# A change to a kernel

A Trainium2 kernel in raw Bass. Each change is traced through the code before it is run; then its result is given, and at the end why.

## The inputs

From the reference program:

~~~python
kernel_name = 'mk_macaron_d2_jaxref_r8_87f0fd'
~~~

The reference program's inputs, by name, type and shape:

~~~text
L0_attn_x: float32 [8, 256, 128]
L0_attn_ocr_context: float32 [4, 256, 128]
L0_attn_Wq: float32 [128, 128]
L0_attn_bq: float32 [128]
L0_attn_Wk: float32 [128, 128]
L0_attn_bk: float32 [128]
L0_attn_Wv: float32 [128, 128]
L0_attn_bv: float32 [128]
L0_attn_Wo: float32 [128, 128]
L0_attn_bo: float32 [128]
L0_attn_ocr_bias: float32 [128]
L0_ffn_Win: float32 [128, 64]
L0_ffn_bin_: float32 [64]
L0_ffn_W1: float32 [64, 16]
L0_ffn_b1: float32 [64, 16]
L0_ffn_W2: float32 [64, 16]
L0_ffn_b2: float32 [64]
L0_ffn_Wout: float32 [64, 128]
L0_ffn_bout: float32 [128]
L1_attn_W_dq: float32 [64, 128]
L1_attn_W_uq: float32 [128, 64]
L1_attn_W_dkv: float32 [64, 128]
L1_attn_W_uk: float32 [128, 64]
L1_attn_W_uv: float32 [128, 64]
L1_attn_W_o: float32 [128, 128]
L1_ffn_w_gate: float32 [352, 128]
L1_ffn_w_up: float32 [352, 128]
L1_ffn_w_down: float32 [128, 352]
~~~

## The kernel

This version passes the check below. Parts that the changes do not touch are left out, as marked.

~~~python
import numpy as np
import concourse.bass as bass
from concourse import mybir
from contextlib import ExitStack
B, S, D = 8, 256, 128
P = 128
H, HD = 16, 8
NT = B * S // P
M, INNER = 64, 16
KVL, QL = 64, 64
FI = 352
BLK = 16
NPART = 3
NQK = NPART * NPART * HD
NST = NQK + NPART
EPS = 1e-5
BAND = 2
BAND_UNIT = 10.0
QSCALE = BAND_UNIT / HD ** 0.5
HH = H // 2
HA = 6
NEG = -1e30
ROUND = 1.5 * 2.0 ** 22
EXP_BITS = 0x7F800000
TIE_DOWN = 1.0 - 2.0 ** -22
STOP = 99
def build(nc, A, out_d):
    f32, bf16, i32 = mybir.dt.float32, mybir.dt.bfloat16, mybir.dt.int32
    ALU, ACT, AX = mybir.AluOpType, mybir.ActivationFunctionType, mybir.AxisListType
    ctx = ExitStack()
    sems = {}
    def sem(name):
        if name not in sems:
            sems[name] = ctx.enter_context(nc.semaphore(name))
        return sems[name]
    with ctx:
        def sb(name, shape, dt=f32):
            return ctx.enter_context(nc.sbuf_tensor(name, shape, dt))
        psum = ctx.enter_context(nc.psum_tensor("psum", [P, 8, 512], f32))
        bank = [psum[:, i] for i in range(8)]
        x = sb("x", [P, NT, D])
        ident = sb("ident", [P, P])
# ... lines 43 to 92 left out
        wdT = sb("wdT", [P, 3, D])
        def two(name, shape, dt=f32):
            return [sb(f"{name}{i}", shape, dt) for i in range(2)]
        stat = two("stat", [P, 4, 6])
        mv = two("mv", [P, 4, 2])
        carrier = sb("carrier", [P, 1])
        veps = two("veps", [P, 4])
        rstd = two("rstd", [P, 4])
        xn = two("xn", [P, 4, D])
        xT = two("xT", [D, 512])
        s_sb = two("s_sb", [P, 256])
        h_sb = two("h_sb", [P, INNER, 256])
        g_sb = two("g_sb", [P, 256])
        qk_f = [two("q_f", [D, 2, S]), two("k_f", [D, 2, S])]
        qk_r = [sb("q_r", [D, 2, S]), sb("k_r", [D, 2, S])]
        parts = [two("q_parts", [D, 2, NPART, S], bf16), two("k_parts", [D, 2, NPART, S], bf16)]
        q_dram = nc.dram_tensor("q_dram", (2, B, NPART, NPART, HD, H, S), bf16).ap()
        k_dram = nc.dram_tensor("k_dram", (2, B, NPART, HD, H, S), bf16).ap()
        v_all = sb("v_all", [P, NT, H, HD + 1])
        v_b = two("v_b", [P, 2, H, HD + 1])
        qst = [sb(f"qst{i}", [NST, HH, S], bf16) for i in range(4)]
        kst = [sb(f"kst{i}", [NST, HH, S], bf16) for i in range(4)]
        nm3 = two("nm3", [P, HH, 3])
        nm = two("nm", [P, HH, 2])
        nmr = sb("nmr", [P, HH * 2])
        nmb = sb("nmb", [P, NPART, HH * 2], bf16)
        nmp = two("nmp", [P, NPART, 32])
        nmT = two("nmT", [NPART * 32, P], bf16)
        pexp = [h_sb[0][:, 4 * i:4 * i + 4].rearrange("p (e a) c -> p e (a c)", e=2) for i in range(4)]
        rsum = sb("rsum", [P, 2, HH, 1])
        o_sb = two("o_sb", [P, 2, H, HD])
        oT = sb("oT", [D, 2, P])
        def quant_buffers(tag, width):
            return {k: sb(f"{tag}_{k}", [P, width]) for k in "vptq"} | \
                   {k: sb(f"{tag}_{k}", [P, width // BLK]) for k in ("am", "sc", "rr", "rs")}
        hbuf = quant_buffers("hb", 2 * FI)
        xbuf = quant_buffers("xb", 2 * D)
        fx_q = two("fx_q", [P, 2 * D])
        fxT = two("fxT", [D, 2 * P])
        sg = sb("sg", [P, 2, FI])
        hh = sb("hh", [P, 2, FI])
        hq = two("hq", [P, 2, FI])
        hT = two("hT", [P, 3, 2 * P])
        block = ctx.enter_context(nc.Block())
        def wait(eng, name, value):
            if isinstance(value, int) and value <= 0:
                return
            eng.wait_ge(sem(name), value)
        def skewed(eng, first, n, front, back):
            front(first, 0)
            front(first + 1, 1)
            back(first, 0)
            with eng.Fori(1, n // 2) as i:
                front(2 * i + first, 0)
                back(2 * i + (first - 1), 1)
                front(2 * i + (first + 1), 1)
                back(2 * i + first, 0)
            back(first + n - 1, 1)
        def nothing(u, par):
            pass
        def tiles(lo, n):
            return x[:, bass.ds(lo, n)]
# ... lines 155 to 173 left out
        def ln_pool(pool, nu, par, nt):
            pool.wait_ge(sem("ln_veps"), nu + 1)
            nc.gpsimd.tensor_tensor(rstd[par][:, 0:nt], veps[par][:, 0:nt], mhalf[:, 0:nt], ALU.pow).then_inc(sem("ln_rstd"), 1)
        def xT_pe(pe, nu, tu, par):
            pe.wait_ge(sem("ln_xn"), nu + 1)
            wait(pe, "xT_copied", tu)
            for t in range(4):
                last = nc.tensor.transpose(bank[0][:, t * P:(t + 1) * P], xn[par][:, t], ident[:])
            last.then_inc(sem("xT_ps"), 1)
            pe.wait_ge(sem("xT_copied"), tu + 1)
        def xT_act(act, tu, par, reader, count):
            act.wait_ge(sem("xT_ps"), tu + 1)
            wait(act, reader, count)
            nc.scalar.activation(xT[par][:], bank[0], ACT.Copy).then_inc(sem("xT_copied"), 1)
        def bias_pool(pool, lo, nt, bias, ready, value, done):
            pool.wait_ge(sem(ready), value)
            nc.gpsimd.tensor_tensor(tiles(lo, nt), tiles(lo, nt), bias[:].unsqueeze(1).to_broadcast([P, nt, D]), ALU.add).then_inc(sem(done), 1)
        def ffn_phase(inst, nu0, tu0, before):
            f0, NU = 4 * inst, 4
            nd = INNER - HA
            def pe_front(pe, u, par):
                xT_pe(pe, u + (nu0 - f0), u + (tu0 - f0), par)
                wait(pe, "f_s", u)
                nc.tensor.matmul(bank[1][0:M, 0:256], win[:], xT[par][:, 0:256], start=True, stop=True)
                nc.tensor.matmul(bank[1][M:P, 0:256], win[:], xT[par][:, 256:512], start=True, stop=True).then_inc(sem("f_sps"), 1)
# ... lines 199 to 214 left out
            def act_front(act, u, par):
                xT_act(act, u + (tu0 - f0), par, "f_sps", u - 1 if inst == 0 else u)
                act.wait_ge(sem("f_sps"), u + 1)
                wait(act, "f_gps", u - 1)
                wait(act, "f_hd", (u - 1) * nd)
                nc.scalar.activation(s_sb[par][:], bank[1][:, 0:256], ACT.Identity, bias=bin2[:, 0:1]).then_inc(sem("f_s"), 1)
                act.wait_ge(sem("f_s"), u + 1)
                for j in range(HA):
                    nc.scalar.activation(h_sb[par][:, j], s_sb[par][:], ACT.Relu, bias=b1[:, j:j + 1], scale=w1[:, j:j + 1]).then_inc(sem("f_ha"), 1)
            def act_back(act, u, par):
                act.wait_ge(sem("f_gps"), u + 1)
                wait(act, "f_ops", u - 1)
                nc.scalar.activation(g_sb[par][:], bank[2 + par][:, 0:256], ACT.Identity, bias=b2e[:, 0:1]).then_inc(sem("f_g"), 1)
            def dve_front(dve, u, par):
                lo = 4 * (u - f0)
                ln_dve(dve, u + (nu0 - f0), par, lo, 4, [("xT_ps", u + (tu0 - f0) - 1)])
                dve.wait_ge(sem("f_s"), u + 1)
                wait(dve, "f_gps", u - 1)
                for j in range(HA, INNER):
                    nc.vector.tensor_scalar(h_sb[par][:, j], s_sb[par][:], w1[:, j:j + 1], nb1[:, j:j + 1],
                                            ALU.mult, ALU.max).then_inc(sem("f_hd"), 1)
            def dve_back(dve, u, par):
                lo = 4 * (u - f0)
                dve.wait_ge(sem("f_ops"), u + 1)
                dve.wait_ge(sem("f_xb"), u + 1)
                xs = tiles(lo, 4).rearrange("p (a t) d -> p a (t d)", a=2)
                nc.vector.scalar_tensor_tensor(xs, psum[:, 4 + 2 * par:6 + 2 * par, 0:2 * P], 0.5, xs, ALU.mult, ALU.add).then_inc(sem("f_x"), 1)
            def pool_front(pool, u, par):
                ln_pool(pool, u + (nu0 - f0), par, 4)
                bias_pool(pool, 4 * (u - f0), 4, hbout, "ln_xn", u + (nu0 - f0) + 1, "f_xb")
            return dict(pe=(pe_front, pe_back), act=(act_front, act_back), dve=(dve_front, dve_back),
                        pool=(pool_front, None), first=f0, n=NU, before=before)
        NSAVE = (16 * 2 * NPART, 16 * 2)
        def proj_phase(inst, nu0, tu0, before):
            p0, l0 = 4 * inst, inst == 0
            wq, wk, wv = (wqT, wkT, wvT) if l0 else (wq1, wk1, wv1)
            def pe_front(pe, u, par):
                xT_pe(pe, u + (nu0 - p0), u + (tu0 - p0), par)
                wait(pe, "p_qf", u - 1)
                nc.tensor.matmul(bank[2 + par], wq[:], xT[par][:], start=True, stop=True).then_inc(sem("p_qps"), 1)
                wait(pe, "p_kf", u - 1)
                nc.tensor.matmul(bank[4 + par], wk[:], xT[par][:], start=True, stop=True).then_inc(sem("p_kps"), 1)
                wait(pe, "p_v", u)
                for t in range(4):
                    last = nc.tensor.matmul(bank[1][:, t * P:(t + 1) * P], xT[par][:, t * P:(t + 1) * P], wv[:], start=True, stop=True)
                last.then_inc(sem("p_vps"), 1)
            def act_front(act, u, par):
# ... lines 262 to 266 left out
                else:
                    nc.scalar.activation(qk_f[0][par][:], bank[2 + par], ACT.Copy).then_inc(sem("p_qf"), 1)
                act.wait_ge(sem("p_kps"), u + 1)
                wait(act, "p_kparts", u - 1)
                if l0:
                    nc.scalar.activation(qk_f[1][par][:], bank[4 + par], ACT.Identity, bias=bk[:, 0:1]).then_inc(sem("p_kf"), 1)
                else:
                    nc.scalar.activation(qk_f[1][par][:], bank[4 + par], ACT.Copy).then_inc(sem("p_kf"), 1)
            def saved(eng, which, tag, u, par):
                wait(eng, f"p_{tag}dram", NSAVE[which] * (u - 1))
            def sp_front(sp, u, par):
                sp.wait_ge(sem("p_qparts"), u + 1)
                sp.wait_ge(sem("p_kparts"), u + 1)
                wait(sp, "p_qdram", NSAVE[0] * u)
                wait(sp, "p_kdram", NSAVE[1] * u)
                for e in range(2):
                    el = bass.ds(2 * (u - p0) + e, 1)
                    for j in range(NPART):
                        sp.dma_start(q_dram[inst, el, :, j].rearrange("a i d h t -> (a d h) i t"), parts[0][par][:, e]).then_inc(sem("p_qdram"), 16)
                    sp.dma_start(k_dram[inst, el].rearrange("a j d h t -> (a d h) j t"), parts[1][par][:, e]).then_inc(sem("p_kdram"), 16)
            def split(eng, ops, u, par, which, tag):
                f, r = qk_f[which][par][:], qk_r[which][:]
                def part(k):
                    return parts[which][par][:, :, k]
                eng.wait_ge(sem(f"p_{tag}f"), u + 1)
                saved(eng, which, tag, u, par)
                ops.tensor_copy(part(0), f).then_inc(sem(f"p_{tag}1"), 1)
                eng.wait_ge(sem(f"p_{tag}1"), u + 1)
                wait(eng, f"p_{tag}parts", u)
                ops.tensor_tensor(r, f, part(0), ALU.subtract).then_inc(sem(f"p_{tag}r"), 1)
                eng.wait_ge(sem(f"p_{tag}r"), u + 1)
                ops.tensor_copy(part(1), r).then_inc(sem(f"p_{tag}2"), 1)
                eng.wait_ge(sem(f"p_{tag}2"), u + 1)
                ops.tensor_tensor(part(2), r, part(1), ALU.subtract).then_inc(sem(f"p_{tag}parts"), 1)
            def dve_front(dve, u, par):
                ln_dve(dve, u + (nu0 - p0), par, 4 * (u - p0), 4, [("xT_ps", u + (tu0 - p0) - 1)])
            def dve_back(dve, u, par):
                split(dve, nc.vector, u, par, 1, "k")
                dve.wait_ge(sem("p_vps"), u + 1)
                for t in range(4):
                    dst = v_all[:, bass.ds(4 * (u - p0) + t, 1), :, 0:HD].rearrange("p a h d -> p (a h) d")
                    src = bank[1][:, t * P:(t + 1) * P].rearrange("p (h d) -> p h d", h=H)
                    if l0:
                        last = nc.vector.tensor_tensor(dst, src, bv[:].rearrange("p (h d) -> p h d", h=H), ALU.add)
                    else:
                        last = nc.vector.tensor_copy(dst, src)
                last.then_inc(sem("p_v"), 1)
            def pool_front(pool, u, par):
                ln_pool(pool, u + (nu0 - p0), par, 4)
                if l0:
                    bias_pool(pool, 4 * (u - p0), 4, bo, "ln_xn", u + (nu0 - p0) + 1, "p_xb")
            def pool_back(pool, u, par):
                split(pool, nc.gpsimd, u, par, 0, "q")
            return dict(pe=(pe_front, None), act=(act_front, None), dve=(dve_front, dve_back),
                        pool=(pool_front, pool_back), sp=(sp_front, None), first=p0, n=4, before=before)
        PR = HH // 2
        NSTACK = 16 * (1 + NPART)
        NROW = 16 * NPART
        def attn_phase(inst, before):
            l0 = inst == 0
            q0 = 4 * inst
            b0 = 8 * inst
            def heads(slot):
                return HH * (slot % 2)
            def sp_stack(sp, qd, slot):
                bpar = slot // 2
                el = bass.ds(2 * (qd - q0) + bpar, 1)
                wait(sp, "a_pv", PR * 4 * qd + PR * (slot - 3))
                hs = slice(heads(slot), heads(slot) + HH)
                sp.dma_start(qst[slot][0:NQK], q_dram[inst, el, :, :, :, hs].rearrange("a i j d h t -> (a i j d) h t")).then_inc(sem(f"a_stack{slot}"), 16)
                for i in range(NPART):
                    r = slice(i * NPART * HD, (i + 1) * NPART * HD)
                    sp.dma_start(kst[slot][r], k_dram[inst, el, :, :, hs].rearrange("a j d h t -> (a j d) h t")).then_inc(sem(f"a_stack{slot}"), 16)
                if slot % 2 == 1:
                    sp.dma_start(v_b[bpar][:], v_all[:, bass.ds(4 * (qd - q0) + 2 * bpar, 2)]).then_inc(sem(f"a_vb{bpar}"), 16)
            def sp_rows(sp, qd, slot):
                sp.wait_ge(sem("a_nTc"), 4 * qd + (slot + 1))
                for i in range(NPART):
                    sp.dma_start(qst[slot][NQK + i:NQK + i + 1].rearrange("o h (t q) -> o h t q", q=P),
                                 nmT[slot % 2][32 * i:32 * i + 2 * HH, :]).then_inc(sem(f"a_row{slot}"), 16)
            def pe_scores(pe, qd, slot, p):
                if p == 0:
                    pe.wait_ge(sem(f"a_stack{slot}"), NSTACK * (qd + 1))
                for e in range(2):
                    h = 2 * p + e
                    wait(pe, "a_max", HH * 4 * qd + (HH * slot + h - 1))
                    ps = bank[e]
                    q, k = qst[slot][0:NQK, h], kst[slot][0:NQK, h]
                    if l0:
# ... lines 356 to 364 left out
            def pe_shifted(pe, qd, slot, p):
                if p == 0:
                    pe.wait_ge(sem(f"a_row{slot}"), NROW * (qd + 1))
                wait(pe, "a_exp", PR * 4 * qd + (PR * slot + p - 1))
                for e in range(2):
                    h = 2 * p + e
                    ps = bank[4 + 2 * (p % 2) + e]
                    q, k = qst[slot][:, h], kst[slot][:, h]
                    if l0:
                        nc.tensor.matmul(ps[:, 0:P + BAND], k[:, 0:P], q[:, 0:P + BAND], start=True, stop=False)
                        nc.tensor.matmul(ps[:, 0:P + BAND], identb[:], bandm[:], start=False, stop=True)
                        nc.tensor.matmul(ps[:, P + BAND:S], k[:, 0:P], q[:, P + BAND:S], start=True, stop=True)
                        nc.tensor.matmul(ps[:, S:S + P - BAND], k[:, P:S], q[:, 0:P - BAND], start=True, stop=True)
                        nc.tensor.matmul(ps[:, S + P - BAND:2 * S], k[:, P:S], q[:, P - BAND:S], start=True, stop=False)
                        last = nc.tensor.matmul(ps[:, S + P - BAND:2 * S], identb[:], bandm2[:], start=False, stop=True)
                    else:
                        nc.tensor.matmul(ps[:, 0:P], k[:, 0:P], q[:, 0:P], start=True, stop=False)
                        nc.tensor.matmul(ps[:, 0:P], identb[:], maskkq[:], start=False, stop=True)
                        nc.tensor.matmul(ps[:, P:S], k[:, 0:P], q[:, P:S], start=True, stop=True)
                        nc.tensor.matmul(ps[:, S:S + P], k[:, P:S], q[:, P:S], start=True, stop=False)
                        last = nc.tensor.matmul(ps[:, S:S + P], identb[:], maskkq[:], start=False, stop=True)
                last.then_inc(sem("a_t"), 1)
            def pe_values(pe, qd, slot, p):
                bpar = slot // 2
                if p == 0:
                    pe.wait_ge(sem(f"a_vb{bpar}"), 16 * (qd + 1))
                    wait(pe, "a_o", 4 * qd + slot)
                pe.wait_ge(sem("a_exp"), PR * 4 * qd + (PR * slot + p + 1))
                for e in range(2):
                    h = 2 * p + e
                    for qt in range(2):
                        out = bank[2][:, (qt * HH + h) * (HD + 1):(qt * HH + h + 1) * (HD + 1)]
                        v = v_b[bpar][:, :, heads(slot) + h]
                        if l0:
                            nc.tensor.matmul(out, pexp[p][:, e, qt * P:(qt + 1) * P], v[:, 0], start=True, stop=False)
                            last = nc.tensor.matmul(out, pexp[p][:, e, S + qt * P:S + (qt + 1) * P], v[:, 1], start=False, stop=True)
                        elif qt == 0:
                            last = nc.tensor.matmul(out, pexp[p][:, e, 0:P], v[:, 0], start=True, stop=True)
                        else:
                            nc.tensor.matmul(out, pexp[p][:, e, P:S], v[:, 0], start=True, stop=False)
                            last = nc.tensor.matmul(out, pexp[p][:, e, S:S + P], v[:, 1], start=False, stop=True)
                last.then_inc(sem("a_pv"), 1)
            def pe_maxT(pe, qd, slot):
                pe.wait_ge(sem("a_nmp"), 4 * qd + (slot + 1))
                wait(pe, "a_nTc", 4 * qd + slot)
                if l0 and slot % 2 == 1:
                    wait(pe, "a_y", (2 * qd + slot // 2) - 1)
                nc.tensor.transpose(bank[3][0:NPART * 32, 0:P], nmp[slot % 2][:].rearrange("p i r -> p (i r)"), ident[:]).then_inc(sem("a_nT"), 1)
            def pe_oT(pe, qd, bpar):
                pe.wait_ge(sem("a_o"), 4 * qd + (2 * bpar + 2))
                for qt in range(2):
                    last = nc.tensor.transpose(bank[3][:, qt * P:(qt + 1) * P], o_sb[bpar][:, qt].rearrange("p h d -> p (h d)"), ident[:])
                last.then_inc(sem("a_oT"), 1)
            def pe_y(pe, qd, bpar):
                pe.wait_ge(sem("a_oTc"), 2 * qd + (bpar + 1))
                for qt in range(2):
                    last = nc.tensor.matmul(bank[3][:, qt * P:(qt + 1) * P], oT[:, qt], woT[:], start=True, stop=True)
                last.then_inc(sem("a_yps"), 1)
            def act_exp(act, qd, slot, p):
                act.wait_ge(sem("a_t"), PR * 4 * qd + (PR * slot + p + 1))
                wait(act, "a_pv", PR * 4 * qd + (PR * (slot - 1) + p + 1))
                w = 2 * S if l0 else S + P
                scale = 1.0 / BAND_UNIT if l0 else 1.0 / HD ** 0.5
                nc.scalar.activation(pexp[p][:, :, 0:w], psum[:, 4 + 2 * (p % 2):6 + 2 * (p % 2), 0:w], ACT.Exp, scale=scale).then_inc(sem("a_exp"), 1)
            def act_maxT(act, qd, slot):
                act.wait_ge(sem("a_nT"), 4 * qd + (slot + 1))
                wait(act, f"a_row{(slot - 2) % 4}", NROW * (qd + (1 if slot >= 2 else 0)))
                nc.scalar.activation(nmT[slot % 2][:], bank[3][0:NPART * 32, 0:P], ACT.Copy).then_inc(sem("a_nTc"), 1)
            def act_oT(act, qd, bpar):
                act.wait_ge(sem("a_oT"), 2 * qd + (bpar + 1))
                wait(act, "a_yps", 2 * qd + bpar)
                nc.scalar.activation(oT[:].rearrange("d t q -> d (t q)"), bank[3][:, 0:2 * P], ACT.Copy).then_inc(sem("a_oTc"), 1)
            def dve_max(dve, qd, slot, p):
                for e in range(2):
                    h = 2 * p + e
                    dve.wait_ge(sem("a_s"), HH * 4 * qd + (HH * slot + h + 1))
                    if l0:
                        nc.vector.tensor_reduce(nm[slot % 2][:, h], bank[e].rearrange("p (t k) -> p t k", t=2), AX.X, ALU.max,
                                                negate=True).then_inc(sem("a_max"), 1)
                    else:
                        nc.vector.tensor_reduce(nm3[slot % 2][:, h], bank[e][:, 0:3 * P].rearrange("p (t k) -> p t k", t=3), AX.X, ALU.max,
                                                negate=True).then_inc(sem("a_max"), 1)
            def dve_split(dve, qd, slot):
                u = 4 * qd + slot
                dve.wait_ge(sem("a_max"), HH * 4 * qd + HH * (slot + 1))
                if not l0:
                    nc.vector.tensor_copy(nm[slot % 2][:, :, 0], nm3[slot % 2][:, :, 0])
                    nc.vector.tensor_tensor(nm[slot % 2][:, :, 1], nm3[slot % 2][:, :, 1], nm3[slot % 2][:, :, 2], ALU.min).then_inc(sem("a_nm"), 1)
                    dve.wait_ge(sem("a_nm"), u - (4 * q0 - 1))
                m = nm[slot % 2][:].rearrange("p h t -> p (h t)")
                nc.vector.tensor_copy(nmb[:, 0], m).then_inc(sem("a_n1"), 1)
                dve.wait_ge(sem("a_n1"), u + 1)
                nc.vector.tensor_tensor(nmr[:], m, nmb[:, 0], ALU.subtract).then_inc(sem("a_n2"), 1)
                dve.wait_ge(sem("a_n2"), u + 1)
                nc.vector.tensor_copy(nmb[:, 1], nmr[:]).then_inc(sem("a_n3"), 1)
                dve.wait_ge(sem("a_n3"), u + 1)
                nc.vector.tensor_tensor(nmb[:, 2], nmr[:], nmb[:, 1], ALU.subtract).then_inc(sem("a_n4"), 1)
                dve.wait_ge(sem("a_n4"), u + 1)
                wait(dve, "a_nT", u - 1)
                nc.vector.tensor_copy(nmp[slot % 2][:, :, 0:2 * HH], nmb[:]).then_inc(sem("a_nmp"), 1)
            def dve_norm(dve, qd, slot):
                u = 4 * qd + slot
                dve.wait_ge(sem("a_pv"), PR * 4 * qd + PR * (slot + 1))
                wait(dve, "a_o", u)
                ps = bank[2][:, 0:2 * HH * (HD + 1)].rearrange("p (t h d) -> p t h d", t=2, h=HH)
                nc.vector.reciprocal(rsum[:], ps[:, :, :, HD:HD + 1]).then_inc(sem("a_rs"), 1)
                dve.wait_ge(sem("a_rs"), u + 1)
                if slot % 2 == 0:
                    if l0:
                        wait(dve, "a_oT", 2 * qd + slot // 2 - 1)
                    else:
                        wait(dve, "a_x", 2 * (qd - q0) + slot // 2 - 1)
                for qt in range(2):
                    last = nc.vector.tensor_tensor(o_sb[slot // 2][:, qt, heads(slot):heads(slot) + HH], ps[:, qt, :, 0:HD],
                                                   rsum[:, qt].to_broadcast([P, HH, HD]), ALU.mult)
                last.then_inc(sem("a_o"), 1)
            def dve_y(dve, qd, bpar):
                dve.wait_ge(sem("a_yps"), 2 * qd + (bpar + 1))
                xs = tiles(4 * (qd - q0) + 2 * bpar, 2)
                nc.vector.tensor_tensor(xs, bank[3][:, 0:2 * P].rearrange("p (t d) -> p t d", t=2), xs, ALU.add).then_inc(sem("a_y"), 1)
            def pool_x(pool, qd, bpar):
                pool.wait_ge(sem("a_o"), 4 * qd + (2 * bpar + 2))
                xs = tiles(4 * (qd - q0) + 2 * bpar, 2)
                nc.gpsimd.tensor_tensor(xs, xs, o_sb[bpar][:].rearrange("p t h d -> p t (h d)"), ALU.add).then_inc(sem("a_x"), 1)
            def neighbour(qd, slot, by):
                return (qd + (slot + by) // 4, (slot + by) % 4)
            def step(eng, which, qd, slot, has_prev, has_1, has_2, has_3):
                prev, n1, n2, n3 = (neighbour(qd, slot, k) for k in (-1, 1, 2, 3))
                done = has_prev and slot % 2 == 0
                db = (prev[0], prev[1] // 2)
                if which == "sp":
                    if has_3:
                        sp_stack(eng, *n3)
                    if has_1:
                        sp_rows(eng, *n1)
                    return
                if which == "pool":
                    if done and not l0:
                        pool_x(eng, *db)
                    return
                for p in range(PR):
                    if which == "pe":
                        pe_shifted(eng, qd, slot, p)
                        if has_2:
                            pe_scores(eng, *n2, p)
                        if p:
                            pe_values(eng, qd, slot, p - 1)
                        elif has_prev:
                            pe_values(eng, *prev, PR - 1)
                        if p == 1 and has_1:
                            pe_maxT(eng, *n1)
                        if p == 2 and done and l0:
                            if has_1:
                                eng.wait_ge(sem("a_nTc"), 4 * n1[0] + (n1[1] + 1))
                            pe_oT(eng, *db)
                        if p == 3 and done and l0:
                            pe_y(eng, *db)
                    if which == "act":
                        act_exp(eng, qd, slot, p)
                        if p == 1 and has_1:
                            act_maxT(eng, *n1)
                        if p == 2 and done and l0:
                            act_oT(eng, *db)
                    if which == "dve":
                        if has_2:
                            dve_max(eng, *n2, p)
                        if p == 1 and has_prev:
                            dve_norm(eng, *prev)
                if which == "dve":
                    if has_2:
                        dve_split(eng, *n2)
                    if done and l0:
                        dve_y(eng, *db)
            def run(eng, which):
                last = (q0 + 3, 3)
                if which == "sp":
                    eng.wait_ge(sem("p_qdram"), NSAVE[0] * (q0 + 4))
                    eng.wait_ge(sem("p_kdram"), NSAVE[1] * (q0 + 4))
                for slot in range(2):
                    if which == "pe":
                        for p in range(PR):
                            pe_scores(eng, q0, slot, p)
                    if which == "dve":
                        for p in range(PR):
                            dve_max(eng, q0, slot, p)
                        dve_split(eng, q0, slot)
                if which == "sp":
                    for slot in range(3):
                        sp_stack(eng, q0, slot)
                    sp_rows(eng, q0, 0)
                if which == "pe":
                    pe_maxT(eng, q0, 0)
                if which == "act":
                    act_maxT(eng, q0, 0)
                for slot in range(4):
                    step(eng, which, q0, slot, slot > 0, True, True, True)
                if which != "pool" or not l0:
                    with eng.Fori(q0 + 1, q0 + 3) as i:
                        for slot in range(4):
                            step(eng, which, i, slot, True, True, True, True)
                for slot in range(4):
                    step(eng, which, q0 + 3, slot, True, slot < 3, slot < 2, slot < 1)
                if which == "pe":
                    pe_values(eng, *last, PR - 1)
                    if l0:
                        pe_oT(eng, q0 + 3, 1)
                        pe_y(eng, q0 + 3, 1)
                if which == "act" and l0:
                    act_oT(eng, q0 + 3, 1)
                if which == "dve":
                    dve_norm(eng, *last)
                    if l0:
                        dve_y(eng, q0 + 3, 1)
                if which == "pool" and not l0:
                    pool_x(eng, q0 + 3, 1)
            return dict(run=run, before=before)
        def quant_dve(dve, src, width, bf, tag, count, readers):
            nb = width // BLK
            def blocks(t):
                return t[:, 0:width].rearrange("p (b k) -> p b k", k=BLK)
            def per_block(t):
                return t[:, 0:nb].unsqueeze(2).to_broadcast([P, nb, BLK])
            for name, v in readers:
                wait(dve, name, v)
            am, sc, rr, rs = (bf[k][:, 0:nb] for k in ("am", "sc", "rr", "rs"))
            v, p, t, q = (bf[k][:, 0:width] for k in "vptq")
            def chain(ins, k):
                ins.then_inc(sem(f"{tag}{k}"), 1)
                dve.wait_ge(sem(f"{tag}{k}"), count)
# ... lines 594 to 600 left out
            chain(nc.vector.scalar_tensor_tensor(t, p, ROUND, v, ALU.mult, ALU.add), 7)
            nc.vector.scalar_tensor_tensor(q, p, -ROUND, t, ALU.mult, ALU.add).then_inc(sem(f"{tag}q"), 1)
        def quant_pool(pool, dst, width, bf, tag, count, readers):
            nb = width // BLK
            pool.wait_ge(sem(f"{tag}q"), count)
            for name, v in readers:
                wait(pool, name, v)
            nc.gpsimd.tensor_tensor(dst.rearrange("p (b k) -> p b k", k=BLK), bf["q"][:, 0:width].rearrange("p (b k) -> p b k", k=BLK),
                                    bf["sc"][:, 0:nb].unsqueeze(2).to_broadcast([P, nb, BLK]), ALU.mult).then_inc(sem(f"{tag}s"), 1)
        KB = (P, P, FI - 2 * P)
        def fp4_phase(inst, nu0, before):
            d0 = 8 * inst
            def pe_front(pe, u, par):
                pe.wait_ge(sem("xqs"), u + 1)
                wait(pe, "d_xT", u)
                for t in range(2):
                    last = nc.tensor.transpose(bank[0][:, t * P:(t + 1) * P], fx_q[par][:, t * D:(t + 1) * D], ident[:])
                last.then_inc(sem("d_xTps"), 1)
                pe.wait_ge(sem("d_xT"), u + 1)
                for t in range(2):
                    wait(pe, "d_sg", 2 * u + t - 1)
                    nc.tensor.matmul(bank[1 + t][:, 0:FI], fxT[par][:, t * P:(t + 1) * P], wgT[:], start=True, stop=True).then_inc(sem("d_gps"), 1)
                    wait(pe, "d_h", 2 * u + t - 1)
                    nc.tensor.matmul(bank[3 + t][:, 0:FI], fxT[par][:, t * P:(t + 1) * P], wuT[:], start=True, stop=True).then_inc(sem("d_ups"), 1)
# ... lines 625 to 639 left out
            def act_front(act, u, par):
                act.wait_ge(sem("d_xTps"), u + 1)
                wait(act, "d_ups", 2 * u - 2)
                nc.scalar.activation(fxT[par][:], bank[0][:, 0:2 * P], ACT.Copy).then_inc(sem("d_xT"), 1)
                for t in range(2):
                    act.wait_ge(sem("d_gps"), 2 * u + (t + 1))
                    wait(act, "d_h", 2 * u + t - 1)
                    nc.scalar.activation(sg[:, t], bank[1 + t][:, 0:FI], ACT.Silu).then_inc(sem("d_sg"), 1)
            def act_back(act, u, par):
                act.wait_ge(sem("d_hTps"), u + 1)
                wait(act, "d_ops", u - 1)
                nc.scalar.activation(hT[par][:, 0:2].rearrange("p c t -> p (c t)"), bank[5], ACT.Copy)
                nc.scalar.activation(hT[par][0:KB[2], 2], bank[6][0:KB[2], 0:2 * P], ACT.Copy).then_inc(sem("d_hT"), 1)
            def dve_front(dve, u, par):
                nu = u + (nu0 - d0)
                ln_dve(dve, nu, par, 2 * (u - d0), 2, [])
                dve.wait_ge(sem("ln_xn"), nu + 1)
                quant_dve(dve, xn[par][:, 0:2].rearrange("p t d -> p (t d)"), 2 * D, xbuf, "xq", u + 1, [("xqs", u)])
            def dve_back(dve, u, par):
                wait(dve, "hqq", u + NW)
                for t in range(2):
                    dve.wait_ge(sem("d_sg"), 2 * u + (t + 1))
                    dve.wait_ge(sem("d_ups"), 2 * u + (t + 1))
                    nc.vector.tensor_tensor(hh[:, t], bank[3 + t][:, 0:FI], sg[:, t], ALU.mult).then_inc(sem("d_h"), 1)
                dve.wait_ge(sem("d_h"), 2 * u + 2)
                quant_dve(dve, hh[:].rearrange("p t n -> p (t n)"), 2 * FI, hbuf, "hq", u + NW + 1, [("hqs", u + NW)])
                dve.wait_ge(sem("d_ops"), u + 1)
                nc.vector.scalar_tensor_tensor(tiles(2 * (u - d0), 2), bank[7][:, 0:2 * P].rearrange("p (t d) -> p t d", t=2), 0.5,
                                               tiles(2 * (u - d0), 2), ALU.mult, ALU.add).then_inc(sem("d_x"), 1)
            def pool_front(pool, u, par):
                ln_pool(pool, u + (nu0 - d0), par, 2)
                quant_pool(pool, fx_q[par][:], 2 * D, xbuf, "xq", u + 1, [("d_xTps", u - 1)])
            def pool_back(pool, u, par):
                quant_pool(pool, hq[par][:].rearrange("p t n -> p (t n)"), 2 * FI, hbuf, "hq", u + NW + 1, [("d_hTps", u - 1)])
            return dict(pe=(pe_front, pe_back), act=(act_front, act_back), dve=(dve_front, dve_back),
                        pool=(pool_front, pool_back), first=d0, n=8, before=before)
        NW = 3
        prep_work, prep_copies = [], []
        def prepare(dst, rows, cols, lhsT, rhs, needs=0, quantised=0):
            n = len(prep_work)
            out = bank[n % 8][0:rows, 0:cols]
            def work(pe, n):
                if quantised:
                    pe.wait_ge(sem("hqs"), quantised)
                wait(pe, "c_pc", max(needs, n - 7))
                if rhs is None:
                    nc.tensor.transpose(out, lhsT, ident[0:lhsT.shape[0], 0:lhsT.shape[0]]).then_inc(sem("c_pe"), 1)
                else:
                    nc.tensor.matmul(out, lhsT, rhs, start=True, stop=True).then_inc(sem("c_pe"), 1)
            prep_work.append(work)
            prep_copies.append((dst, out))
        def by_width(t):
            return t[:].rearrange("j (h d) -> j d h", d=HD)
# ... lines 693 to 714 left out
        def run_phases(eng, which):
            for ph in phases:
                if ph["before"] is not None:
                    eng.wait_ge(sem(ph["before"][0]), ph["before"][1])
                if "run" in ph:
                    ph["run"](eng, which)
                elif ph.get(which):
                    front, back = ph[which]
                    skewed(eng, ph["first"], ph["n"], lambda u, par: front(eng, u, par),
                           (lambda u, par: back(eng, u, par)) if back else nothing)
        @block.sync
        def _(sp):
            xv = A["L0_attn_x"].rearrange("b (t p) d -> p (b t) d", p=P)
            for c in range(4):
                sp.dma_start(x[:, 4 * c:4 * c + 4], xv[:, 4 * c:4 * c + 4]).then_inc(sem("in_x"), 16)
            def load(dst, src, name):
                sp.dma_start(dst, src).then_inc(sem(name), 16)
            def col(v):
                return v.rearrange("(p o) -> p o", o=1)
# ... lines 734 to 750 left out
            load(bo[:], A["L0_attn_bo"].partition_broadcast(P), "in_w")
            sp.wait_ge(sem("c_wz"), 2)
            for dst, name in ((wgn, "L1_ffn_w_gate"), (wun, "L1_ffn_w_up")):
                load(dst[:, 0:2], A[name][0:2 * P].rearrange("(c p) k -> p c k", p=P), "in_w")
                load(dst[0:FI - 2 * P, 2], A[name][2 * P:FI], "in_w")
            sp.wait_ge(sem("c_const"), 1)
            run_phases(sp, "sp")
            ov = out_d.rearrange("b (t p) d -> p (b t) d", p=P)
            name, n = {1: ("f_x", 4), 2: ("p_v", 4), 3: ("a_y", 8), 4: ("f_x", 8), 5: ("d_x", 8), 6: ("p_v", 8), 7: ("a_x", 8)}.get(STOP, ("d_x", 16))
            sp.wait_ge(sem(name), n)
            for c in range(4):
                sp.dma_start(ov[:, 4 * c:4 * c + 4], x[:, 4 * c:4 * c + 4]).then_inc(sem("out"), 16)
            sp.wait_ge(sem("out"), 4 * 16)
        NLOAD = 16 * (12 + 2 + 11 + 3 + 2 + 4)
        @block.gpsimd
        def _(pool):
            nc.gpsimd.memset(wgn[:, 2], 0.0).then_inc(sem("c_wz"), 1)
            nc.gpsimd.memset(wun[:, 2], 0.0).then_inc(sem("c_wz"), 1)
            g = nc.gpsimd
            g.memset(ident[:], 0.0)
# ... lines 771 to 779 left out
            g.affine_select(out=mask_f[:], in_=mask_f[:], compare_op=ALU.is_ge, fill=NEG, base=0,
                            pattern=[[-1, P]], channel_multiplier=1).then_inc(sem("c_m"), 1)
            g.memset(band_f[:], 1.0).then_inc(sem("c_b"), 1)
            pool.wait_ge(sem("c_b"), 1)
            g.affine_select(out=band_f[:], in_=band_f[:], compare_op=ALU.is_ge, fill=0.0, base=0,
                            pattern=[[1, P + 2 * BAND]], channel_multiplier=-1).then_inc(sem("c_b"), 1)
            pool.wait_ge(sem("c_b"), 2)
            g.affine_select(out=band_f[:], in_=band_f[:], compare_op=ALU.is_ge, fill=0.0, base=2 * BAND,
                            pattern=[[-1, P + 2 * BAND]], channel_multiplier=1).then_inc(sem("c_b"), 1)
            g.memset(v_all[:, :, :, HD:HD + 1], 1.0)
            for i in range(2):
                g.memset(nmp[i][:], 0.0)
            for i in range(4):
                last = g.memset(kst[i][:], 1.0)
            last.then_inc(sem("c_const"), 1)
            pool.wait_ge(sem("in_w"), NLOAD)
            for c, (dst, width) in enumerate(((wgn[:].rearrange("p c k -> p (c k)"), 3 * D), (wun[:].rearrange("p c k -> p (c k)"), 3 * D),
                                              (wdn[:], FI))):
                quant_pool(pool, dst, width, hbuf, "hq", c + 1, [])
            pool.wait_ge(sem("c_hb"), 1)
            run_phases(pool, "pool")
        @block.vector
        def _(dve):
# ... lines 803 to 812 left out
            v.tensor_scalar(nb1[:], b1[:], -1.0, None, ALU.mult)
            v.tensor_scalar(hbout[:], bout[:], 0.5, None, ALU.mult).then_inc(sem("c_hb"), 1)
            for j in range(INNER):
                last = v.tensor_scalar(dw2[:, j], ident[:], w2[:, j:j + 1], None, ALU.mult)
            v.tensor_tensor(bqs[:], bq[:], ocr[:], ALU.add)
            v.tensor_tensor(w2b1[:], w2[:], b1[:], ALU.mult).then_inc(sem("c_v"), 1)
            dve.wait_ge(sem("c_v"), 1)
            v.tensor_reduce(b2s[:], w2b1[:, HA:INNER], AX.X, ALU.add)
            v.tensor_scalar(bqs[:], bqs[:], QSCALE, None, ALU.mult).then_inc(sem("c_v"), 1)
            dve.wait_ge(sem("c_v"), 2)
            v.tensor_tensor(b2e[:], b2[:], b2s[:], ALU.add).then_inc(sem("c_small"), 1)
# ... lines 824 to 829 left out
        def _(act):
            for n, (dst, src) in enumerate(prep_copies):
                act.wait_ge(sem("c_pe"), n + 1)
                nc.scalar.activation(dst, src, ACT.Copy).then_inc(sem("c_pc"), 1)
            act.wait_ge(sem("c_small"), 1)
            run_phases(act, "act")
        @block.tensor
        def _(pe):
            pe.wait_ge(sem("in_w"), NLOAD)
            pe.wait_ge(sem("c_id"), 1)
            for n, work in enumerate(prep_work):
                work(pe, n)
            pe.wait_ge(sem("c_pc"), len(prep_work))
            pe.wait_ge(sem("c_masks"), 1)
            pe.wait_ge(sem("c_small"), 1)
            run_phases(pe, "pe")
INS = ["L0_attn_x", "L0_attn_WqT", "L0_attn_bq", "L0_attn_WkT", "L0_attn_bk", "L0_attn_WvT", "L0_attn_bv", "L0_attn_WoT", "L0_attn_bo",
# ... lines 847 to 849 left out
def kernel(**inputs):
# ... lines 851 to 854 left out
    for name in INS:
# ... lines 856 to 859 left out
        A[name] = nc.dram_tensor(f"in_{name}", a.shape, mybir.dt.from_np(a.dtype), kind="ExternalInput").ap()
    out_d = nc.dram_tensor("out_x", (B, S, D), mybir.dt.float32, kind="ExternalOutput").ap()
# ... lines 862 to 864 left out
~~~

## The check

Each version is built for the chip and then run in the instruction-level simulator with its race detector on. The run must end, and the outputs must be finite and agree with the reference within bounds. A version can fail by a data race, a semaphore race, a deadlock, NaN or inf, wrong values, a read of memory that it has not written, or a refusal by the build. The simulator fills memory that was never written with NaN and refuses most reads of bytes that still belong to an earlier tile.

## Change 1, to the kernel above

~~~diff
--- before.py
+++ after.py
@@ -108,8 +108,8 @@
         parts = [two("q_parts", [D, 2, NPART, S], bf16), two("k_parts", [D, 2, NPART, S], bf16)]
         q_dram = nc.dram_tensor("q_dram", (2, B, NPART, NPART, HD, H, S), bf16).ap()
         k_dram = nc.dram_tensor("k_dram", (2, B, NPART, HD, H, S), bf16).ap()
-        v_all = sb("v_all", [P, NT, H, HD + 1])
-        v_b = two("v_b", [P, 2, H, HD + 1])
+        v_all = sb("v_all", [P, NT, H, HD])
+        v_b = two("v_b", [P, 2, H, 32])
         qst = [sb(f"qst{i}", [NST, HH, S], bf16) for i in range(4)]
         kst = [sb(f"kst{i}", [NST, HH, S], bf16) for i in range(4)]
         nm3 = two("nm3", [P, HH, 3])
@@ -119,7 +119,8 @@
         nmp = two("nmp", [P, NPART, 32])
         nmT = two("nmT", [NPART * 32, P], bf16)
         pexp = [h_sb[0][:, 4 * i:4 * i + 4].rearrange("p (e a) c -> p e (a c)", e=2) for i in range(4)]
-        rsum = sb("rsum", [P, 2, HH, 1])
+        ou = two("ou", [P, 2, 2, P])
+        rsum = sb("rsum", [P, 2, HH, HD])
         o_sb = two("o_sb", [P, 2, H, HD])
         oT = sb("oT", [D, 2, P])
         def quant_buffers(tag, width):
@@ -304,7 +305,7 @@
                 split(dve, nc.vector, u, par, 1, "k")
                 dve.wait_ge(sem("p_vps"), u + 1)
                 for t in range(4):
-                    dst = v_all[:, bass.ds(4 * (u - p0) + t, 1), :, 0:HD].rearrange("p a h d -> p (a h) d")
+                    dst = v_all[:, bass.ds(4 * (u - p0) + t, 1)].rearrange("p a h d -> p (a h) d")
                     src = bank[1][:, t * P:(t + 1) * P].rearrange("p (h d) -> p h d", h=H)
                     if l0:
                         last = nc.vector.tensor_tensor(dst, src, bv[:].rearrange("p (h d) -> p h d", h=H), ALU.add)
@@ -337,8 +338,9 @@
                 for i in range(NPART):
                     r = slice(i * NPART * HD, (i + 1) * NPART * HD)
                     sp.dma_start(kst[slot][r], k_dram[inst, el, :, :, hs].rearrange("a j d h t -> (a j d) h t")).then_inc(sem(f"a_stack{slot}"), 16)
-                if slot % 2 == 1:
-                    sp.dma_start(v_b[bpar][:], v_all[:, bass.ds(4 * (qd - q0) + 2 * bpar, 2)]).then_inc(sem(f"a_vb{bpar}"), 16)
+            def pool_vb(pool, qd, bpar):
+                wait(pool, "a_pv", PR * 4 * qd + PR * (2 * bpar - 2))
+                nc.gpsimd.tensor_copy(v_b[bpar][:, :, :, 0:HD], v_all[:, bass.ds(4 * (qd - q0) + 2 * bpar, 2)]).then_inc(sem("a_vb"), 1)
             def sp_rows(sp, qd, slot):
                 sp.wait_ge(sem("a_nTc"), 4 * qd + (slot + 1))
                 for i in range(NPART):
@@ -387,28 +389,34 @@
             def pe_values(pe, qd, slot, p):
                 bpar = slot // 2
                 if p == 0:
-                    pe.wait_ge(sem(f"a_vb{bpar}"), 16 * (qd + 1))
-                    wait(pe, "a_o", 4 * qd + slot)
+                    pe.wait_ge(sem("a_vb"), 2 * qd + (bpar + 1))
+                    wait(pe, "a_ou", 4 * qd + slot)
                 pe.wait_ge(sem("a_exp"), PR * 4 * qd + (PR * slot + p + 1))
                 for e in range(2):
                     h = 2 * p + e
+                    out = bank[2][32 * (h % 4):32 * (h % 4) + 32, (h // 4) * S:(h // 4 + 1) * S]
+                    v = v_b[bpar][:, :, heads(slot) + h]
+                    nc.tensor.matmul(out, v[:, 0], pexp[p][:, e, 0:S], start=True, stop=False)
+                    if l0:
+                        last = nc.tensor.matmul(out, v[:, 1], pexp[p][:, e, S:2 * S], start=False, stop=True)
+                    else:
+                        last = nc.tensor.matmul(out[:, P:S], v[:, 1], pexp[p][:, e, S:S + P], start=False, stop=True)
+                last.then_inc(sem("a_pv"), 1)
+            def pe_ouT(pe, qd, slot):
+                pe.wait_ge(sem("a_ou"), 4 * qd + (slot + 1))
+                wait(pe, "a_o", 4 * qd + slot)
+                if l0:
+                    wait(pe, "a_y", 2 * qd + slot // 2)
+                for g in range(2):
                     for qt in range(2):
-                        out = bank[2][:, (qt * HH + h) * (HD + 1):(qt * HH + h + 1) * (HD + 1)]
-                        v = v_b[bpar][:, :, heads(slot) + h]
-                        if l0:
-                            nc.tensor.matmul(out, pexp[p][:, e, qt * P:(qt + 1) * P], v[:, 0], start=True, stop=False)
-                            last = nc.tensor.matmul(out, pexp[p][:, e, S + qt * P:S + (qt + 1) * P], v[:, 1], start=False, stop=True)
-                        elif qt == 0:
-                            last = nc.tensor.matmul(out, pexp[p][:, e, 0:P], v[:, 0], start=True, stop=True)
-                        else:
-                            nc.tensor.matmul(out, pexp[p][:, e, P:S], v[:, 0], start=True, stop=False)
-                            last = nc.tensor.matmul(out, pexp[p][:, e, S:S + P], v[:, 1], start=False, stop=True)
-                last.then_inc(sem("a_pv"), 1)
+                        last = nc.tensor.transpose(bank[3][:, (2 * qt + g) * P:(2 * qt + g + 1) * P], ou[slot % 2][:, g, qt], ident[:])
+                last.then_inc(sem("a_ouT"), 1)
             def pe_maxT(pe, qd, slot):
                 pe.wait_ge(sem("a_nmp"), 4 * qd + (slot + 1))
                 wait(pe, "a_nTc", 4 * qd + slot)
-                if l0 and slot % 2 == 1:
-                    wait(pe, "a_y", (2 * qd + slot // 2) - 1)
+                wait(pe, "a_o", 4 * qd + (slot - 2))
+                if l0 and slot % 2 == 0:
+                    wait(pe, "a_y", 2 * qd + (slot // 2) - 1)
                 nc.tensor.transpose(bank[3][0:NPART * 32, 0:P], nmp[slot % 2][:].rearrange("p i r -> p (i r)"), ident[:]).then_inc(sem("a_nT"), 1)
             def pe_oT(pe, qd, bpar):
                 pe.wait_ge(sem("a_o"), 4 * qd + (2 * bpar + 2))
@@ -430,6 +438,10 @@
                 act.wait_ge(sem("a_nT"), 4 * qd + (slot + 1))
                 wait(act, f"a_row{(slot - 2) % 4}", NROW * (qd + (1 if slot >= 2 else 0)))
                 nc.scalar.activation(nmT[slot % 2][:], bank[3][0:NPART * 32, 0:P], ACT.Copy).then_inc(sem("a_nTc"), 1)
+            def act_ou(act, qd, slot):
+                act.wait_ge(sem("a_pv"), PR * 4 * qd + PR * (slot + 1))
+                wait(act, "a_ouT", 4 * qd + (slot - 1))
+                nc.scalar.activation(ou[slot % 2][:].rearrange("p g t q -> p (g t q)"), bank[2], ACT.Copy).then_inc(sem("a_ou"), 1)
             def act_oT(act, qd, bpar):
                 act.wait_ge(sem("a_oT"), 2 * qd + (bpar + 1))
                 wait(act, "a_yps", 2 * qd + bpar)
@@ -464,20 +476,17 @@
                 nc.vector.tensor_copy(nmp[slot % 2][:, :, 0:2 * HH], nmb[:]).then_inc(sem("a_nmp"), 1)
             def dve_norm(dve, qd, slot):
                 u = 4 * qd + slot
-                dve.wait_ge(sem("a_pv"), PR * 4 * qd + PR * (slot + 1))
+                dve.wait_ge(sem("a_ouT"), 4 * qd + (slot + 1))
                 wait(dve, "a_o", u)
-                ps = bank[2][:, 0:2 * HH * (HD + 1)].rearrange("p (t h d) -> p t h d", t=2, h=HH)
-                nc.vector.reciprocal(rsum[:], ps[:, :, :, HD:HD + 1]).then_inc(sem("a_rs"), 1)
+                ps = bank[3].rearrange("p (t h r) -> p t h r", t=2, h=HH)
+                nc.vector.reciprocal(rsum[:], ps[:, :, :, HD:2 * HD]).then_inc(sem("a_rs"), 1)
                 dve.wait_ge(sem("a_rs"), u + 1)
                 if slot % 2 == 0:
                     if l0:
                         wait(dve, "a_oT", 2 * qd + slot // 2 - 1)
                     else:
                         wait(dve, "a_x", 2 * (qd - q0) + slot // 2 - 1)
-                for qt in range(2):
-                    last = nc.vector.tensor_tensor(o_sb[slot // 2][:, qt, heads(slot):heads(slot) + HH], ps[:, qt, :, 0:HD],
-                                                   rsum[:, qt].to_broadcast([P, HH, HD]), ALU.mult)
-                last.then_inc(sem("a_o"), 1)
+                nc.vector.tensor_tensor(o_sb[slot // 2][:, :, heads(slot):heads(slot) + HH], ps[:, :, :, 0:HD], rsum[:], ALU.mult).then_inc(sem("a_o"), 1)
             def dve_y(dve, qd, bpar):
                 dve.wait_ge(sem("a_yps"), 2 * qd + (bpar + 1))
                 xs = tiles(4 * (qd - q0) + 2 * bpar, 2)
@@ -499,8 +508,11 @@
                         sp_rows(eng, *n1)
                     return
                 if which == "pool":
-                    if done and not l0:
-                        pool_x(eng, *db)
+                    if slot % 2 == 0:
+                        if has_2:
+                            pool_vb(eng, n2[0], n2[1] // 2)
+                        if done and not l0:
+                            pool_x(eng, *db)
                     return
                 for p in range(PR):
                     if which == "pe":
@@ -511,17 +523,21 @@
                             pe_values(eng, qd, slot, p - 1)
                         elif has_prev:
                             pe_values(eng, *prev, PR - 1)
-                        if p == 1 and has_1:
+                        if p == 0 and has_1:
                             pe_maxT(eng, *n1)
-                        if p == 2 and done and l0:
+                        if p == 1 and has_prev:
                             if has_1:
                                 eng.wait_ge(sem("a_nTc"), 4 * n1[0] + (n1[1] + 1))
+                            pe_ouT(eng, *prev)
+                        if p == 2 and done and l0:
                             pe_oT(eng, *db)
                         if p == 3 and done and l0:
                             pe_y(eng, *db)
                     if which == "act":
                         act_exp(eng, qd, slot, p)
-                        if p == 1 and has_1:
+                        if p == 0 and has_prev:
+                            act_ou(eng, *prev)
+                        if p == 0 and has_1:
                             act_maxT(eng, *n1)
                         if p == 2 and done and l0:
                             act_oT(eng, *db)
@@ -556,9 +572,11 @@
                     pe_maxT(eng, q0, 0)
                 if which == "act":
                     act_maxT(eng, q0, 0)
+                if which == "pool":
+                    pool_vb(eng, q0, 0)
                 for slot in range(4):
                     step(eng, which, q0, slot, slot > 0, True, True, True)
-                if which != "pool" or not l0:
+                if True:
                     with eng.Fori(q0 + 1, q0 + 3) as i:
                         for slot in range(4):
                             step(eng, which, i, slot, True, True, True, True)
@@ -566,11 +584,14 @@
                     step(eng, which, q0 + 3, slot, True, slot < 3, slot < 2, slot < 1)
                 if which == "pe":
                     pe_values(eng, *last, PR - 1)
+                    pe_ouT(eng, *last)
                     if l0:
                         pe_oT(eng, q0 + 3, 1)
                         pe_y(eng, q0 + 3, 1)
-                if which == "act" and l0:
-                    act_oT(eng, q0 + 3, 1)
+                if which == "act":
+                    act_ou(eng, *last)
+                    if l0:
+                        act_oT(eng, q0 + 3, 1)
                 if which == "dve":
                     dve_norm(eng, *last)
                     if l0:
@@ -786,7 +807,9 @@
             pool.wait_ge(sem("c_b"), 2)
             g.affine_select(out=band_f[:], in_=band_f[:], compare_op=ALU.is_ge, fill=0.0, base=2 * BAND,
                             pattern=[[-1, P + 2 * BAND]], channel_multiplier=1).then_inc(sem("c_b"), 1)
-            g.memset(v_all[:, :, :, HD:HD + 1], 1.0)
+            for i in range(2):
+                g.memset(v_b[i][:, :, :, HD:2 * HD], 1.0)
+                g.memset(v_b[i][:, :, :, 2 * HD:], 0.0)
             for i in range(2):
                 g.memset(nmp[i][:], 0.0)
             for i in range(4):
~~~

### Trace

1. Hunks in order.
 - `v_all` loses its ones column; `v_b` becomes `[P, 2, H, 32]`.
 - New `ou` (two, `[P,2,2,P]`); `rsum` grows to `[P,2,HH,HD]`.
 - The `dve_back` destination in `v_all` is now whole rows.
 - The SP DMA of `v_b` (sems `a_vb0/1`) becomes `pool_vb` (sem `a_vb`).
 - `pe_values` puts v stationary and writes `bank[2]` by quadrant `h % 4`, columns `(h // 4) * S`.
 - New `pe_ouT` (four transposes into `bank[3]`, sem `a_ouT`); `pe_maxT` waits change.
 - New `act_ou` (`bank[2]` to `ou`, sem `a_ou`).
 - `dve_norm` reads `bank[3]`.
 - `step` moves maxT to p 0, adds ouT at p 1, adds pool work; `run` adds a pool prologue, the pool loop, and ouT/ou tails.
 - The setup memsets move from `v_all` to `v_b`.

2. Space. `v_b` adds 2·2944 = 5888 bytes per partition, `v_all` drops 1024, `ou` adds 4096, `rsum` adds 448: net 9408. Lines 43 to 92 are left out, so the total cannot be formed. The printed buffers come to roughly 173 KB, against about 208 KiB usable.

3. Layout of the new product. `v[:, 0]` is `[128 keys, 32]`, the moving operand is `[128, 256]`, and `out` is `[32, 256]`. Rows 0..7 hold sums, 8..15 the denominator (ones), 16..31 zeros. Head 5 lands on partitions 32..63, columns 256..511. Eight heads fill all 128 partitions and 512 columns, so `act_ou` reads nothing unwritten. After the copy, `ou[:, g, qt]` transposes to columns `(2*qt+g)*128`. Head 5, qt 1 sits at (2+1)·128 + 32 = 416, and the view `(t h r)` gives 256 + 5·32 = 416. They agree. `rsum` and both slices are `[P,2,8,8]`; the multiply has one PSUM input.

4. Keys against queries. In `pe_shifted` l0, columns 0:S are keys 0 and S:2S keys 1, each over 256 queries; the two matmuls match. Otherwise S:S+P is keys 1 by queries 128..255, and it is added to `out[:, P:S]`. That is the causal layout.

5. Does `start=True` of head 4 destroy head 0 in the same quadrant? The Trainium skill's PSUM page says `first_mm` clears bits, not data, over the bank and the quadrants written. Head 0 has had its last accumulation by then (p 0 against p 2). For l1 the second matmul covers columns already written by head h's first, so it adds there; columns 0:P need no further add. `stop` on half the columns has no stated effect. Output partition 96 is a column tile the TensorE page lists (0/32/64/96).

6. Bank 2 order. `act_ou(prev)` waits `a_pv` ≥ 4·(u+1), which is the whole slot. The next `pe_values` at p 0 waits `a_ou` ≥ 4·qd+slot. First trip: slot 1 waits 1, given by `act_ou` of slot 0. `ou` reuse: `a_ouT` ≥ u−1 means the transposes of u−2 are complete. Closed by those waits.

7. Bank 3 has four PE writers. At step s, maxT serves u' = s+1. The last ouT was for s−2, whose reader gives `a_o` = s−1 = u'−2, the value waited. Y was last written at an even step: for u' = 6 (s = 5), step 4 wrote y of pair 1, needing `a_y` ≥ 2; the line gives 2·1+1−1 = 2. For odd u' the earlier even maxT has already waited. ouT for u = 4 at s = 5 needs y of pair 1, `a_y` ≥ 2: 2·1+0 = 2. For u = 5 at s = 6 the newest y is still pair 1: 2. It also waits `a_nTc` of the neighbour, so ACT has read maxT. `pe_oT` waits `a_o`, so the norm has read; `pe_y` waits `a_oTc`. Last slot: `has_1` is false, no maxT was issued, and the wait is rightly absent.

8. `v_b` supply. Pool counts per instance: 1 in the prologue, 2 in the first step group, 4 in the loop, 1 in the last group = 8. PE wants `2*qd+bpar+1`: 1, 2, …, 8, then 9 at qd = 4. Reuse: for bpar 1, `a_pv` ≥ 16·qd covers slots 2 and 3 of qd−1; for bpar 0, 16·qd−8 covers slots 0 and 1.

9. Who orders `pool_vb(q0, 0)` after the DVE write of `v_all`? The removed DMA sat behind SP's `p_qdram`/`p_kdram` waits; at qd 0 the new copy has no wait of its own. `run_phases` has every engine wait `ph["before"]`, but the phase list is left out. In the printed code PE's first `pe_scores` writes `bank[1]` (e = 1) with `a_max` ≥ 0 skipped, and `bank[1]` is read by the DVE instructions ending in `p_v`. SP's DMA waits follow `p_kparts`, which precedes `p_v` for the last u. So only `before` can have ordered that in the passing version, and it binds the pool too. This is a deduction, since the line itself is unseen.

10. Memsets of `v_b`: PE reads the ones and zeros. The last memset raises `c_const`, SP waits for it, and PE waits on SP's `a_stack` DMAs. GpSimd copy and memset touch disjoint columns on the same engine. `v_all` is now written in full by DVE, with no column left over.

11. Deadlock, middle step s. PE p 0: shifted needs `a_row` (previous step); values(prev,3) needs the previous step's exp; maxT needs `a_nmp` of n1, made at the end of DVE's step s−1, with `a_y` right after it. ACT p 0: exp, then `act_ou` needs that values, then `act_maxT` needs that transpose; all are issued by PE in p 0. PE p 1: values(s,0) needs exp(s,0) and `a_ou`; then `a_nTc`; then ouT. DVE's norm sits after max p 1, whose scores PE issues in p 1 before ouT. PE p 2 scores need `a_max` only through head 3. `pe_oT` needs the norm; ACT p 2 has exp(s,2) first, whose scores PE issued earlier. Pool: `pool_vb` needs PE p 0 of its own step, `pool_x` needs that step's norm, and PE wants the copy two steps later. No cycle is found.

12. Tails. PE's `pe_ouT(last)` follows values(last,3); ACT runs `act_ou(last)`; DVE then norms; l0 goes on to oT and y. Each new semaphore has one incrementing engine. Between instances `ou`, `rsum` and bank 2 are drained by `a_ou` and `a_o` before `a_y` or `a_x` reaches 8.

13. Weighing. No fault is found in the printed lines. The riskiest new access is the first `pool_vb` read of `v_all`, closed by the `before` wait in `run_phases` as argued in step 9. Smaller residues are the unseen space total and the partly stopped l1 group. The forecast is that the version will pass.

Verdict before the run: it passes the check (chance of passing: 82 in 100).

### Result

The version passed the check.

## Why change 1 passed

A near version failed with a data race:

~~~text
PsumBankConflict: PSUM bank conflict (core 0): PE WRITE(psum) and the earlier DVE READ(psum) both use PSUM bank 3, partitions 0-31, and nothing orders them: the earlier instruction is DVE instruction #486 and engine PE is only synchronized with DVE instructions through #485.
Prior Instruction I-1926 : DVE TensorTensor wait:S[a_yps]>=7 out=[dt.float32@x_set+1536:[[2048, 128], [1, 256]]] in=[dt.float32@psum_set+1536:[[4096, 128], [1, 256]], dt.float32@x_set+1536:[[2048, 128], [1, 256]]] op=AluOpType.add  update:S[a_y]++1
[cut]
~~~

From that version to this one:

~~~diff
--- before.py
+++ after.py
@@ -405,4 +405,7 @@
             def pe_ouT(pe, qd, slot):
                 pe.wait_ge(sem("a_ou"), 4 * qd + (slot + 1))
+                wait(pe, "a_o", 4 * qd + slot)
+                if l0:
+                    wait(pe, "a_y", 2 * qd + slot // 2)
                 for g in range(2):
                     for qt in range(2):
~~~

The likeliest break is bank 3, which PE writes through `pe_maxT`, `pe_ouT`, `pe_oT` and `pe_y` while DVE and ACT read it. In most steps the waits of `pe_maxT` at p 0 also cover `pe_ouT` at p 1: `wait(pe, "a_o", 4 * qd + (slot - 2))` is the same count that `pe_ouT(*prev)` needs, and its `a_y` line covers the last y.

The last step has `has_1` false, so no `pe_maxT` runs there, and `pe_ouT` had only `a_ou`. The message fits that place. The DVE instruction waits `a_yps` >= 7, which is `dve_y(3, 0)`: 2·3 + 0 + 1 = 7, issued at the end of step slot 2. The PE instruction is cut off, but is likely the transposes of `pe_ouT(3, 2)` in step slot 3. PE was synchronized through DVE #485 only, so #486, the `a_y` increment, was unordered.

The added `wait(pe, "a_y", 2 * qd + slot // 2)` gives 2·3 + 1 = 7 there, which is that increment. The added `a_o` wait gives 14 there and 15 for the tail's `pe_ouT(*last)`; its own absence was not run alone.

The rule is the PSUM page's: engines must be ordered per bank and quadrant. The message names partitions 0-31 of bank 3.

On a chip. No chip run of this version is shown, and a pass in the simulator leaves that open.

The trace in hindsight. Step 7 decided it: it names the four PE writers and checks the new `a_y` wait of `pe_ouT`, at u = 4 and u = 5, but not its new `a_o` wait. There `pe_maxT` has already waited for the same `a_y` count. The places where the `pe_ouT` lines alone hold were not counted: `pe_ouT(3, 2)` with `a_y` at 7, `pe_ouT(7, 2)` of the second instance with `a_o` at 30, and the tail of each instance with `a_o` at 15 and 31; step 7 notes only that "no maxT was issued". Step 13 ranked the first `pool_vb` read as the riskiest.

Step 9 rested on the left-out phase list, and step 2 on a total that cannot be formed; the pass settles both for the simulator and build. It also settles the cycle search of step 11.

To carry over. When several PE writers share a PSUM bank and one writer's waits cover another, check each step where the covering writer is skipped, such as the last step and the tail, and count whether the remaining writer waits for the bank's last reader itself.
